# A change to a kernel

A Trainium2 kernel in raw Bass. Each change is traced through the code before it is run; then its result is given, and at the end why.

## The inputs

The reference program's inputs, by name, type and shape:

~~~text
x: float32 [6250, 128]
src: int32 [206250]
dst: int32 [206250]
edge_attr_64: float32 [206250, 64]
edge_weight: float32 [206250]
L0_gnn_Wk: float32 [128, 128]
L0_gnn_bk: float32 [128]
L0_gnn_Wm: float32 [128, 128]
L0_gnn_bm: float32 [128]
L0_gnn_Wq: float32 [128, 128]
L0_gnn_bq: float32 [128]
L0_gnn_W1: float32 [128, 128]
L0_gnn_b1: float32 [128]
L0_gnn_gamma: float32 [128]
L0_gnn_beta: float32 [128]
L0_gnn_W2: float32 [128, 128]
L0_gnn_b2: float32 [128]
L1_gnn_Wq: float32 [128, 128]
L1_gnn_bq: float32 [128]
L1_gnn_Wk: float32 [128, 128]
L1_gnn_bk: float32 [128]
L1_gnn_Wv: float32 [128, 128]
L1_gnn_bv: float32 [128]
L1_gnn_We: float32 [64, 8]
L1_gnn_be: float32 [8]
L1_gnn_Wo: float32 [128, 128]
L1_gnn_bo: float32 [128]
L2_gnn_W: float32 [4, 128, 32]
L2_gnn_a_src: float32 [4, 32, 1]
L2_gnn_a_dst: float32 [4, 32, 1]
L3_gnn_W1: float32 [128, 128]
L3_gnn_b1: float32 [128]
L3_gnn_W2: float32 [128, 128]
L3_gnn_b2: float32 [128]
~~~

## The kernel

This version passes the check below. Parts that the changes do not touch are left out, as marked.

~~~python
from contextlib import ExitStack
import concourse.bass as bass
from concourse import mybir
F32 = mybir.dt.float32
I32 = mybir.dt.int32
I16 = mybir.dt.int16
BF16 = mybir.dt.bfloat16
ALU = mybir.AluOpType
ACT = mybir.ActivationFunctionType
AX = mybir.AxisListType
P = 128
N, D, E = 6250, 128, 206250
EF = 64
BPG = 4
NG = -(-N // (P * BPG))
NB = NG * BPG
NPAD = NB * P
GN = BPG * P
T = 1612
EP = P * T
K = 13
IT = T // K
assert EP >= E and T % (2 * K) == 0
PADN = 6271
assert N <= PADN < NPAD
NN = PADN // P + 1
C = 2048
LOGC, LOGP = 11, 7
KE = 2 * K
# ... lines 30 to 48 left out
    def do(self, ins):
        self.did(ins)
        self.wait()
# ... lines 52 to 60 left out
def graph_layers_kernel(nc, A, out):
    with ExitStack() as ctx:
# ... lines 63 to 65 left out
        def S(name):
            if name not in sems:
                sems[name] = ctx.enter_context(nc.semaphore(name))
            return sems[name]
# ... lines 70 to 73 left out
        def line(v):
            return Line(v, S("line_steps"), line_total)
        def dram(name, shape, dt=F32):
            return nc.dram_tensor(name, shape, dt).ap()
# ... lines 78 to 85 left out
        xsb = sb("xsb", [P, NB, D])
        ident = sb("ident", [P, P])
        ones = sb("ones", [P, P])
        before = sb("before", [P, P])
        after = sb("after", [P, P])
# ... lines 91 to 99 left out
        b2_0 = sb("b2_0", [P, D])
# ... lines 101 to 110 left out
        oth_i = [sb(f"oth_i{o}", [P, T + 2 * K], I32) for o in range(2)]
        restart = [sb(f"restart{o}", [P, IT, K + 1], BF16) for o in range(2)]
        ew = sb("ew", [P, T])
        endix = [sb(f"endix{o}", [P, NB], I32) for o in range(2)]
        spos = [sb(f"spos{o}", [P, NB], I32) for o in range(2)]
# ... lines 116 to 120 left out
        WS = 264
        region = sb("region", [P, 2 * K * (WS + D)])
        rows_s = [region[:, b * K * WS:(b + 1) * K * WS].rearrange("p (t w) -> p t w", w=WS) for b in range(2)]
        rows_d = [region[:, 2 * K * WS + b * K * D:2 * K * WS + (b + 1) * K * D].rearrange("p (t w) -> p t w", w=D) for b in range(2)]
        ix_s = [sb(f"ix_s{b}", [P, K], I32) for b in range(2)]
# ... lines 126 to 138 left out
        def w_view(n):
            a = work[:, at[0]:at[0] + n]
            at[0] += n
            assert at[0] <= WORK
# ... lines 143 to 153 left out
        def spare(a, n):
            assert a + n <= NEAR_K
# ... lines 156 to 164 left out
        X = region[:, 0:C]
        Y = region[:, C:2 * C]
        eid_i = region[:, 2 * C:3 * C].bitcast(I32)
        HT = T // 2
        raw_src = region[:, 0:T].bitcast(I32)
        raw_dst = region[:, 2 * C:2 * C + T].bitcast(I32)
        same = region[:, 0:T]
        cmp_n = region[:, C:2 * C]
        seg_i = region[:, 3 * C:3 * C + T].bitcast(I32)
        segf = [region[:, C:C + T], region[:, 3 * C + T:3 * C + 2 * T]]
        seg16 = [region[:, 2 * C:2 * C + HT], region[:, 3 * C + 2 * T:3 * C + 2 * T + HT]]
        unread_signs = [a.bitcast(BF16) for a in seg16]
        dst_rows = [region[:, a:a + HT].bitcast(I16) for a in (2 * C, 2 * C + HT, 3 * C, 3 * C + HT)]
        near_all = region[:, 0:NPAD].rearrange("p (j d) -> p j d", d=D)
        h3_all = near_all
        nid_i = sb("nid_i", [P, NB], I32)
        part_i = sb("part_i", [P, 8], I32)
        diag2 = sb("diag2", [P, 2, P])
        end_rows = [sb(f"end_rows{o}", [P, 2 * P]) for o in range(2)]
        ends_i = sb("ends_i", [P, 2], I32)
        ends_f = sb("ends_f", [P, 2])
# ... lines 186 to 188 left out
        NB2 = IT // 2
        assert NB2 >= NB
        nt_c = [sb(f"nt_c{o}", [P, NB2 + 1]) for o in range(2)]
        nt_q = [sb(f"nt_q{o}", [P, NB]) for o in range(2)]
# ... lines 193 to 195 left out
        hT_all = region[:, 0:NPAD]
        hst = sb("hst", [P, BPG, D])
        hst2 = sb("hst2", [P, BPG, D])
# ... lines 199 to 203 left out
        ln_a = sb("ln_a", [P, 4, NB])
        nt_f = sb("nt_f", [P, 3, NB])
        stat = sb("stat", [P, NB, 2, H0])
# ... lines 207 to 215 left out
        def ends(q):
            return work[:, 2048:2048 + NB * q.W].rearrange("p (j w) -> p j w", w=q.W)
        tabs2 = [tab, region[:, NPAD:NPAD + BPG * 3 * D].rearrange("p (j w) -> p j w", w=3 * D)]
        unread = work[:, 3 * C:3 * C + NPAD].rearrange("p (j d) -> p j d", d=D)
        tab_flat = tab[:, :, :].rearrange("p j w -> p (j w)")
        tab_m = [tab_flat[:, b * GN:(b + 1) * GN].rearrange("p (j d) -> p j d", d=D) for b in range(2)]
        src_rows = [work[:, 0:HT].bitcast(I16), work[:, HT:2 * HT].bitcast(I16), region[:, 2 * C + HT:2 * C + 2 * HT].bitcast(I16),
                    region[:, 3 * C + 2 * T:3 * C + 2 * T + HT].bitcast(I16), tab_flat[:, 0:HT].bitcast(I16)]
        pays = [pay0, hst2[:, :, :].rearrange("p j d -> p (j d)")[:, 0:KP * PW].rearrange("p (t w) -> p t w", w=PW)]
        payT = hst[:, :, :].rearrange("p j d -> p (j d)")[:, 0:PT * P].rearrange("p (k r) -> p k r", r=P)
        psrow_src = [stat[:, :, :, :].rearrange("p j a h -> p (j a h)")[:, b * K * 12:(b + 1) * K * 12] for b in range(2)]
        keys_dram = dram("keys_in", [2, P, C])
        sorted_dram = dram("keys_sorted", [2, P * C])
        pay_dram = dram("payload", [EP, PW])
        paya_dram = dram("payload_by_dst", [EP, PW])
        q0_t = dram("q0", [NN * P, D])
        k0_t = dram("k0", [NN * P, D])
        qm0_t = dram("qm0", [NN * P, 264])
        q1_t = dram("q1", [NN * P, D])
        kv1_t = dram("kv1", [NN * P, 2 * D])
        h2_t = dram("h2", [NN * P, D + 4])
        ed2_t = dram("ed2", [NN * P, 4])
        x3_t = dram("x3", [NN * P, D])
        keyrow_t = [dram(f"keyrow{o}", [P, T], I16) for o in range(2)]
        qxb_t = dram("start_rows_by_src", [EP + NPAD, D])
        qxa_t = dram("start_rows_by_dst", [EP + NPAD, D])
        edx_t = dram("start_ed2", [EP + NPAD, 4])
        class Pass:
            def __init__(self, name, H, dh, soft, tabs, tabd, near, W):
                self.name, self.H, self.dh, self.soft = name, H, dh, soft
                self.tabs, self.tabd, self.near, self.W = tabs, tabd, near, W
# ... lines 247 to 250 left out
                self.ps = dram(f"state_{name}", [EP + 1, W])
# ... lines 252 to 268 left out
            def on(self, what, value):
                return self.s(what), value + self.base(what)
# ... lines 271 to 274 left out
        P3 = Pass("p3", 1, D, False, x3_t, None, None, D)
# ... lines 276 to 290 left out
        P3.steps, P3.needs = 3, [("j3_out", 16 * NG)]
# ... lines 292 to 301 left out
        def constants_pool(g):
# ... lines 303 to 309 left out
            g.iota(nid_i[:, :], [[P, NB]], base=0, channel_multiplier=1).then_inc(S("consts"), 1)
# ... lines 311 to 327 left out
        def zeros_sp(sp, a, z):
            sp.dma_start(qxb_t[0:EP, :].rearrange("(p r c) w -> p r (c w)", p=P, c=4)[:, a:z, :],
                         zero_t[:, :].unsqueeze(1).to_broadcast([P, z - a, 4 * D])).then_inc(S("zeroed"), 16)
        def zeros_ed_sp(sp):
            c = T // 13
            sp.dma_start(edx_t[0:EP, :].rearrange("(p r c) w -> p r (c w)", p=P, c=c),
                         zero_t[:, 0:4 * c].unsqueeze(1).to_broadcast([P, 13, 4 * c])).then_inc(S("zeroed"), 16)
        def zeros_chunk_sp(sp, i):
            c = 2 * K // 2
            sp.dma_start(qxa_t[0:EP, :].rearrange("(p r) w -> p (r w)", p=P)[:, bass.ds(i * (2 * K * D), 2 * K * D)].rearrange("p (r w) -> p r w", w=2 * D),
                         zero_t[:, 0:2 * D].unsqueeze(1).to_broadcast([P, c, 2 * D])).then_inc(S("zeroed_a"), 16)
        def padding_dve(v):
            nc.vector.memset(X.bitcast(I32), PADN).then_inc(S("padded"), 1)
            nc.vector.memset(Y.bitcast(I32), PADN).then_inc(S("padded"), 1)
            nc.vector.memset(xsb[:, N // P:NB, :], 0.0).then_inc(S("padded"), 1)
            nc.vector.memset(next_i[:, :], PADN).then_inc(S("padded"), 1)
            nc.vector.memset(eps_t[:, :], EPS).then_inc(S("padded"), 1)
            nc.vector.memset(ctz[:, :], 0.0).then_inc(S("dummies"), 1)
            for o in range(2):
                nc.vector.memset(oth_i[o][:, T:T + 2 * K], 0).then_inc(S("dummies"), 1)
# ... lines 348 to 353 left out
            nc.vector.memset(seg_i[PAD_ROW:P, PAD_COL:T], PADN).then_inc(S("dummies"), 1)
            nc.vector.memset(oth_i[1][PAD_ROW:P, PAD_COL:T], PADN).then_inc(S("dummies"), 1)
# ... lines 356 to 363 left out
            nc.vector.memset(hst2[:, :, :], 0.0).then_inc(S("dummies"), 1)
# ... lines 365 to 375 left out
        def loads_sp(sp):
# ... lines 377 to 383 left out
            full, rest = E // C, E % C
# ... lines 385 to 387 left out
            for name, dst in (("src", X), ("dst", Y)):
                d = dst.bitcast(I32)
                sp.dma_start(d[0:full, :], A[name][0:full * C].rearrange("(p c) -> p c", c=C)).then_inc(S("ends_in"), 16)
                sp.dma_start(d[full:full + 1, 0:rest], A[name][full * C:E].rearrange("(p c) -> p c", p=1)).then_inc(S("ends_in"), 16)
            whole = N // P
            sp.dma_start(xsb[:, 0:whole, :], A["x"][0:whole * P, :].rearrange("(j p) w -> p j w", p=P)).then_inc(S("x_in"), 16)
            sp.dma_start(xsb[0:N - whole * P, whole, :], A["x"][whole * P:N, :]).then_inc(S("x_in"), 16)
# ... lines 395 to 497 left out
        def sort_dve(v, o):
# ... lines 499 to 540 left out
            for lp in range(1, LOGP + 1):
# ... lines 542 to 548 left out
                if lp > 1:
                    for y in range(2):
                        to, a = turn_quarters(b.oth, y), turn_quarters(b.cur, y)
                        order((to[:, 0], to[:, 1]), a[:, 0], a[:, 1])
# ... lines 553 to 566 left out
            assert q.k == SORT_STEPS, (q.k, SORT_STEPS)
            assert b.cur is SORTED_AT
# ... lines 569 to 571 left out
        def sort_act(act, o, lp):
            for back in range(2):
                turn = 2 * (lp - 1) + back
                for h in range(2):
                    act.wait_ge(S("sort_turns"), o * SORT_TURNS + 2 * turn + (2 if back and lp == 1 else h + 1))
                    if back:
                        to, a = turn_quarter(uppers, 2 + h), turn_quarter(sum_ps, 2 + h)
                    else:
                        to, a = pairs(turn_half(uppers, h), lp - 1)[1], pairs(turn_half(sum_ps, h), lp - 1)[1]
                    nc.scalar.copy(to, a).then_inc(S("sort_uppers"), 1)
# ... lines 582 to 594 left out
        def sort_sp(sp, o):
            if o:
                sp.dma_start(X, keys_dram[1]).then_inc(S("sort_in"), 16)
            else:
                zeros_ed_sp(sp)
                zeros_sp(sp, 0, ZERO_FIRST)
                proj0_sp(sp)
                zeros_sp(sp, ZERO_FIRST + NG * ZERO_BETWEEN, ZERO_ROWS)
            sp.wait_ge(S("sort_steps"), (o + 1) * SORT_STEPS)
            sp.dma_start(sorted_dram[o, :].rearrange("(p c) -> p c", c=C), SORTED_AT).then_inc(S("sort_out"), 16)
            sp.wait_ge(S("sort_out"), o * 16 + 16)
        PER = 2 * BPG
        def proj_on(nm, what, value):
            before = "j1 j2 j3".split().index(nm)
            return S("proj_" + what), value + before * (NG + (what in ("tr", "ht")))
        def norm_dve(v, nm, g, q=None):
            n = nb(g)
            q = q or Seq(v, S(nm + "_steps"), g * PER)
            mv = ln_mv[:, g % 2]
            for j in range(n):
                q.did(nc.vector.bn_stats(out=ln_stat[:, j, :], in_=xsb[:, g * BPG + j, :]))
# ... lines 616 to 620 left out
        def factors_dve(v, nm, g):
            q = line(v)
            factor, shift = blocks(ln_a[:, 2, :], g), blocks(ln_a[:, 0, :], g)
            v.wait_ge(*proj_on(nm, "sqrt", g + 1))
# ... lines 625 to 627 left out
        def sqrt_act(act, nm, g):
            act.wait_ge(*proj_on(nm, "var", g + 1))
            nc.scalar.activation(blocks(ln_a[:, 3, :], g), ln_mv[:, g % 2, 0:nb(g), 1], ACT.Sqrt, bias=eps_t[:, 0:1]).then_inc(S("proj_sqrt"), 1)
        def norm_act(act, nm, g):
            act.wait_ge(*proj_on(nm, "scale", g + 1))
            if nm != "j3":
                act.wait_ge(*proj_on(nm, "tr", g + 1))
            for j in range(nb(g)):
                k = g * BPG + j
                to = h3_all[:, k, :] if nm == "j3" else hst[:, j, :]
                ins = nc.scalar.activation(to, xsb[:, k, :], ACT.Relu, scale=ln_a[:, 2, k:k + 1], bias=ln_a[:, 0, k:k + 1])
            ins.then_inc(S("proj_norm"), 1)
        def take_dve(v, nm, ncol, g):
            n, b = nb(g), g % 2
            v.wait_ge(*proj_on(nm, "mm", g + 1))
# ... lines 643 to 645 left out
            to = tabs2[b][:, 0:n, 0:ncol]
            if nm == "j1":
                ins = nc.vector.tensor_tensor(to, psB[:, 0:n, 0:ncol], bcat1[:, :].unsqueeze(1).to_broadcast([P, n, ncol]), ALU.add)
            else:
                ins = nc.vector.tensor_copy(to, psB[:, 0:n, 0:ncol])
            ins.then_inc(S("proj_tab"), 1)
        def proj_turn_pe(pe, nm, g):
            pe.wait_ge(*proj_on(nm, "norm", g + 1))
            pe.wait_ge(*proj_on(nm, "ht", g + 1))
# ... lines 655 to 657 left out
        def proj_pe(pe, nm, w, ncol, g):
            pe.wait_ge(*proj_on(nm, "ht", g + 2))
            if g:
                pe.wait_ge(*proj_on(nm, "tab", g))
# ... lines 662 to 664 left out
        def proj_act(act, nm, g):
            sqrt_act(act, nm, g)
            norm_act(act, nm, g)
            act.wait_ge(*proj_on(nm, "tr", g + 2))
            nc.scalar.copy(hT[:, 1, 0:nb(g) * P], psA[:, 0:nb(g) * P]).then_inc(S("proj_ht"), 1)
        def proj_sp(sp, nm, tabs):
            for g in range(NG):
                sp.wait_ge(*proj_on(nm, "norm" if nm == "j3" else "tab", g + 1))
                for t, a, z in tabs:
                    src = blocks(h3_all, g) if nm == "j3" else tabs2[g % 2][:, 0:nb(g), a:z]
                    sp.dma_start(rows_of(t, g), src).then_inc(S("j3_out" if nm == "j3" else f"{nm}_out{g % 2}"), 16)
        def beside_sort_dve(v):
            flag_dve(v)
            q = line(v)
            v.wait_ge(S("act_made"), 2 * NB + 2)
# ... lines 680 to 686 left out
        def norm0_act(act):
            act.wait_ge(S("dummies"), DUMMIES)
            act.wait_ge(S("x_in"), 32)
            for j in range(NB):
                nc.scalar.activation(unread[:, j, :], xsb[:, j, :], ACT.Identity, accum_out=ln_a[:, 0, j:j + 1]).then_inc(S("act_made"), 1)
            act.wait_ge(S("act_made"), NB)
            nc.scalar.mul(ln_a[:, 1, :], ln_a[:, 0, :], -1.0 / D).then_inc(S("act_made"), 1)
            act.wait_ge(S("act_made"), NB + 1)
# ... lines 695 to 697 left out
            act.wait_ge(S("act_made"), 2 * NB + 1)
# ... lines 699 to 730 left out
        def proj0_sort_pe(pe):
            pe.wait_ge(S("act_made"), 2 * NB + 5)
# ... lines 733 to 764 left out
        def scatter_pool(g_, nm, a, z, t):
            for g in range(NG):
                g_.wait_ge(*proj_on(nm, "tab", g + 1))
# ... lines 768 to 771 left out
        def edges_in(sp, what, sem):
            full, rest = E // T, E % T
            for name, dst in what:
                for a, z in ((0, full // 16 * 16), (full // 16 * 16, full)):
                    sp.dma_start(dst[a:z, 0:T], A[name][a * T:z * T].rearrange("(p t) -> p t", t=T)).then_inc(sem, 16)
                sp.dma_start(dst[full:full + 1, 0:rest], A[name][full * T:E].rearrange("(p t) -> p t", p=1)).then_inc(sem, 16)
# ... lines 778 to 780 left out
        def dst_act(act, again):
# ... lines 782 to 786 left out
            def do(ins):
                did(ins)
                act.wait_ge(S("dst_steps"), steps[0])
# ... lines 790 to 811 left out
            assert steps[0] == base + DST_STEPS, steps
# ... lines 813 to 817 left out
        def dst_pool(g_, again):
# ... lines 819 to 821 left out
            for j in range(NN):
                if j >= 4:
                    g_.wait_ge(S("nt_counted"), again * NN + j - 3)
                g_.indirect_dma_start(dst_rows[j % 4], None, keyrow_t[1], bass.IndirectOffsetOnAxis(ap=nt_i[1][:, j:j + 1], axis=0))\
# ... lines 826 to 837 left out
        def again_dve(v):
# ... lines 839 to 843 left out
            q.do(nc.vector.tensor_scalar(oth_i[1][:, 0:T], raw_dst, 0x3FFFF, 0, ALU.bitwise_and, ALU.bitwise_or))
# ... lines 845 to 850 left out
            act.sem_inc(S("dst_steps"), DST_STEPS)
            act.sem_inc(S("nt_counted"), NN)
        PARTS = [0, 4, 12, 28, 44, NN]
        ROWS_LEAD = 2
        DST_AT = 3
        def src_sp(sp):
            sp.dma_start(raw_src, sorted_dram[0, 0:EP].bitcast(I32).rearrange("(p t) -> p t", t=T)).then_inc(S("raw_in"), 16)
            sp.wait_ge(S("tables_made"), 2)
            sp.dma_start(keyrow_t[0], seg16[0].bitcast(I16)).then_inc(S("keyrow_out"), 16)
        def src_pe(pe):
            pe.wait_ge(S("tables_made"), 1)
            nc.tensor.matmul(psC[:, 0:2 * P], ones[:, :], diag2[:, :, :].rearrange("p a b -> p (a b)"), start=True, stop=True).then_inc(S("ends_rows"), 1)
# ... lines 863 to 878 left out
        def src_pool(g_):
# ... lines 880 to 882 left out
            for g in range(NG + ROWS_LEAD):
                if g < NG:
                    for j in range(g * BPG, g * BPG + nb(g)):
# ... lines 886 to 890 left out
                        g_.indirect_dma_start(src_rows[j % 5], None, keyrow_t[0], bass.IndirectOffsetOnAxis(ap=nt_i[0][:, j:j + 1], axis=0))\
# ... lines 892 to 894 left out
                if g >= ROWS_LEAD:
                    k = g - ROWS_LEAD
                    g_.wait_ge(S("nodes_ready"), k + 1)
                    for j in range(k * BPG, k * BPG + nb(k)):
                        g_.indirect_dma_start(qxb_t, bass.IndirectOffsetOnAxis(ap=spos[0][:, j:j + 1], axis=0), near_qk[:, 0, j, :], None).then_inc(S("spread_out"), 16)
        def spread_dst_pool(g_):
            g_.wait_ge(S("zeroed_a"), 16 * (IT // 2))
            for j in range(NN):
                g_.indirect_dma_start(qxa_t, bass.IndirectOffsetOnAxis(ap=spos[1][:, j:j + 1], axis=0), near_qk[:, 1, j, :], None).then_inc(S("spread_out"), 16)
# ... lines 904 to 918 left out
            q.do(nc.vector.tensor_scalar(endix[o][:, a:z], t, float(EP), None, ALU.add))
        def src_dve(v):
            q = line(v)
            v.wait_ge(S("nt_counted"), 2 * NN)
            v.wait_ge(S("dst_steps"), 2 * DST_STEPS)
            proj0_wait(v)
            bias_dve(v, b2_0, q)
            v.wait_ge(S("raw_in"), 32)
            for h in range(2):
                c = h * (T - 1)
                q.did(nc.vector.tensor_scalar(ends_i[:, h:h + 1], raw_src[:, c:c + 1], 13, 0x1FFF, ALU.logical_shift_right, ALU.bitwise_and))
            q.wait()
            q.do(nc.vector.tensor_copy(ends_f[:, :], ends_i[:, :]))
# ... lines 932 to 940 left out
            def parts(i):
                a, z = PARTS[i], PARTS[i + 1]
                n = z - a
                to = cmp_n[:, 0:n * P].rearrange("p (j r) -> p j r", r=P)
                q.do(nc.vector.tensor_tensor(to, end_rows[0][:, 0:P].unsqueeze(1).to_broadcast([P, n, P]),
                                             nid[:, a:z].unsqueeze(2).to_broadcast([P, n, P]), ALU.is_le))
                q.do(nc.vector.tensor_reduce(nt_q[0][:, a:z], to, AX.X, ALU.add))
# ... lines 948 to 950 left out
            def rest_of_keys():
                q.did(nc.vector.tensor_copy(head_i[0][:, :], seg_i[:, 0:1]))
                q.did(nc.vector.tensor_scalar(oth_i[0][:, 0:T], raw_src, 0x1FFF, 0, ALU.bitwise_and, ALU.bitwise_or))
                q.do(nc.vector.tensor_copy(segf[0], seg_i))
            def counts():
                q.do(nc.vector.tensor_tensor_scan(cnt[:, :], same, ones[:, 0:1].to_broadcast([P, T]), 0.0, ALU.mult, ALU.add))
# ... lines 957 to 985 left out
        def payload_in(sp, c):
# ... lines 987 to 989 left out
            r0 = c * (P * KE)
# ... lines 991 to 996 left out
            for j, (a, z, k) in enumerate(parts):
# ... lines 998 to 1001 left out
                sp.dma_start(attrs[b][a:z, 0:k, :], A["edge_attr_64"][bass.ds(r, n), :].rearrange("(p t) w -> p t w", t=k)).then_inc(done, 16)
                sp.dma_start(pcol_i[b][a:z, 0:k], A["src"][bass.ds(r, n)].rearrange("(p t) -> p t", t=k)).then_inc(done, 16)
                sp.dma_start(pcol_f[b][a:z, 0:k], A["edge_weight"][bass.ds(r, n)].rearrange("(p t) -> p t", t=k)).then_inc(done, 16)
        def payload_out(sp, c):
            sp.wait_ge(S("pay_made"), c + 1)
            for t in (pay_dram, paya_dram):
                sp.dma_start(t[bass.ds(c * (P * KE), P * KE), :].rearrange("(p t) w -> p (t w)", t=KE), pays[c % 2][:, 0:KE, :].rearrange("p t w -> p (t w)")).then_inc(S(f"pay_out{c % 2}"), 16)
# ... lines 1009 to 1056 left out
        def paysort_pool(g_):
            for b in range(2):
                g_.wait_ge(S(f"pay_out{b}"), 16 * NPAY)
            with g_.Fori(0, IT // 2) as i:
                for b in range(2):
# ... lines 1062 to 1064 left out
                    g_.tensor_copy(ix_s[b][:, :], oth_i[1][:, bass.ds(i * (2 * K) + b * K, K)]).then_inc(S(f"paya_ix{b}"), 1)
                    g_.wait_ge(S(f"paya_ix{b}"), i + 1)
                    g_.sem_inc(S("pool_go"), 1)
                    for k in range(K):
                        g_.indirect_dma_start(pay[b][:, k, :], None, pay_dram, bass.IndirectOffsetOnAxis(ap=ix_s[b][:, k:k + 1], axis=0))\
                          .then_inc(S(f"paya_in{b}"), 16)
        def paysort_dve(v):
            for b in range(2):
                v.sem_inc(S(f"paya_cols{b}"), 1)
            with v.Fori(0, IT // 2) as i:
                for b in range(2):
                    v.wait_ge(S(f"paya_in{b}"), i * (16 * K) + 16 * K)
                    cols = bass.ds(i * (2 * K) + b * K, K)
                    nc.vector.tensor_copy(oth_i[1][:, cols], pay[b][:, :, 0]).then_inc(S(f"paya_cols{b}"), 1)
                    nc.vector.tensor_copy(ew[:, cols], pay[b][:, :, 1]).then_inc(S(f"paya_cols{b}"), 1)
            for b in range(2):
                v.wait_ge(S(f"paya_cols{b}"), IT + 1)
# ... lines 1082 to 1084 left out
        def paysort_sp(sp):
            for b in range(2):
                sp.sem_inc(S(f"paya_out{b}"), 16)
            with sp.Fori(0, IT // 2) as i:
                for b in range(2):
                    sp.wait_ge(S(f"paya_in{b}"), i * (16 * K) + 16 * K)
                    sp.dma_start(paya_dram.rearrange("(p t) w -> p t w", t=T)[:, bass.ds(i * (2 * K) + b * K, K), :],
                                 pay[b][:, :, :]).then_inc(S(f"paya_out{b}"), 16)
            for b in range(2):
                sp.wait_ge(S(f"paya_out{b}"), 16 * (IT // 2) + 16)
        def pass_pool(g_, q):
            wd_s = q.tabs.shape[1]
            for nm in q.needs:
                g_.wait_ge(S(nm[0]), nm[1])
            if q.near is not None:
                g_.indirect_dma_start(head[:, 0:q.HF], None, q.tabd, bass.IndirectOffsetOnAxis(ap=head_i[q.o][:, 0:1], axis=0)).then_inc(q.s("head_in"), 16)
            with g_.Fori(0, IT // 2) as i:
                for b in range(2):
                    g_.wait_ge(*q.on(f"free{b}", i + 1))
                    if q is P1:
                        g_.wait_ge(q.own(f"next{b}"), i + 1)
                    g_.sem_inc(S("pool_go"), 1)
                    for k in range(K):
                        g_.indirect_dma_start(rows_s[b][:, k, 0:wd_s], None, q.tabs, bass.IndirectOffsetOnAxis(ap=ix_s[b][:, k:k + 1], axis=0))\
                          .then_inc(q.own(f"rows{b}"), 16)
        def heads(t, q):
            return t[:, 0:q.H, :]
        def f_by_t(a, f):
            return a[:, 0:f * (K + 1)].rearrange("p (f t) -> p f t", t=K + 1)
        def head_rows(q, at=0):
            base = near_ps[:, D * (K + 1):] if q is PB else sum_ps[:, HEADS_AT:]
            return base[:, at:at + q.H * (K + 1)].rearrange("p (h t) -> p h t", t=K + 1)
        def weights_at(q, b):
            if q is P3:
                return near_ps[:, b * 512:b * 512 + K]
            return sum_ps[:, HEADS_AT:HEADS_AT + q.H * K].rearrange("p (h t) -> p h t", t=K)
        def decay_at(q, b):
            return q.abig if q is PB or q is P3 and b else q.bv
        def terms(q):
            return f_by_t(q.bv if q is PB else sum_ps, q.F)
        def pass_dve(v, q):
# ... lines 1126 to 1139 left out
            for b in range(2):
                nc.vector.tensor_copy(ix_s[b][:, :], oth_i[q.o][:, b * K:(b + 1) * K]).then_inc(q.s(f"free{b}"), 1)
            def hold_rows(n):
                v.wait_ge(*q.on("made", n * q.made + q.made))
                m = HF * (K + 1)
                nc.vector.tensor_tensor_scan(near_ps[:, 0:m], near_ps[:, 0:m], q.zt[:, 0:m], 0.0, ALU.mult, ALU.add).then_inc(q.s("held"), 1)
            def half(i, b, last):
                c = Seq(v, q.s("steps"), q.base("steps") + b * q.steps, i, 2 * q.steps)
                t0 = i * (2 * K) + b * K
                cols = bass.ds(t0, K)
                rs, rd = rows_s[b], rows_d[b]
                n = i * 2 + b
                s = head_rows(q)[:, :, 1:K + 1]
                def carried():
                    v.wait_ge(*q.on("carried", n + 1))
                def leave():
                    if q is P1:
# ... lines 1157 to 1159 left out
                    c.did(nc.vector.tensor_copy(ix_s[b][:, :], oth_i[q.o][:, bass.ds(t0 + 2 * K, K)]))
# ... lines 1161 to 1165 left out
                if q in (PB, PA, P1):
                    nc.vector.tensor_tensor(q.prod, rs[:, :, 0:D], hv[:, :, 1:K + 1].rearrange("p f t -> p t f"), ALU.mult).then_inc(q.s("dotted"), 1)
# ... lines 1168 to 1173 left out
                if q is PA:
                    c.wait()
                    c.did(nc.vector.tensor_tensor(heads(ww, q), s, rs[:, :, 2 * D:2 * D + H].rearrange("p t h -> p h t"), ALU.subtract))
# ... lines 1177 to 1182 left out
                if q is P2:
                    sums = heads(s_max, q)[:, :, 1:K + 1]
                    nc.vector.tensor_tensor(sums, rs[:, :, D:D + H].rearrange("p t h -> p h t"), hv[:, :, 1:K + 1], ALU.add).then_inc(q.s("dotted"), 1)
# ... lines 1186 to 1188 left out
                if q.soft:
# ... lines 1190 to 1197 left out
                    else:
                        c.did(nc.vector.tensor_copy(rsh[:, :, 1:K + 1], restart[q.o][:, bass.ds(n, 1), 1:K + 1].to_broadcast([P, H, K])))
                    v.wait_ge(*q.on("laid", n + 1))
# ... lines 1201 to 1206 left out
                if q.soft or q is PA:
# ... lines 1208 to 1211 left out
                    elif q.early:
                        maxima_dve(v, q, line(v))
# ... lines 1214 to 1217 left out
                if q is P3:
                    carried()
                    c.did(nc.vector.tensor_tensor(bvv[:, :, 1:K + 1].rearrange("p f t -> p t f"), rs[:, :, 0:D],
                                                  w.unsqueeze(2).to_broadcast([P, K, D]), ALU.mult))
                elif q is PA:
                    c.do(nc.vector.tensor_tensor(w, w, rs[:, :, 2 * D + H:2 * D + 2 * H].rearrange("p t h -> p h t"), ALU.mult))
                    c.did(nc.vector.tensor_tensor(bvh[:, :, :, 1:K + 1].rearrange("p h j t -> p t h j"), rs[:, :, D:2 * D].rearrange("p t (h j) -> p t h j", h=H),
# ... lines 1225 to 1232 left out
                if not q.soft:
                    v.wait_ge(*q.on("laid", n + 1))
# ... lines 1235 to 1251 left out
        def near_start_act(act, q, i, b):
            n = i * 2 + b
            if isinstance(i, int) and i == 0 and b == 0:
                act.wait_ge(*q.on("head_in", 16))
                nc.scalar.copy(f_by_t(q.zt, q.HF)[:, :, 0:1], head[:, 0:q.HF].unsqueeze(2)).then_inc(q.s("made"), 1)
# ... lines 1257 to 1260 left out
            nc.scalar.activation(f_by_t(near_ps, q.HF), restart[q.o][:, bass.ds(n, 1), :].to_broadcast([P, q.HF, K + 1]), ACT.Exp).then_inc(q.s("made"), 1)
# ... lines 1262 to 1264 left out
        def restarts_act(act, q, n):
            nc.scalar.copy(heads(rst, q)[:, :, 1:K + 1], restart[q.o][:, bass.ds(n, 1), 1:K + 1].to_broadcast([P, q.H, K])).then_inc(q.own("restarts"), 1)
        def next_rows_act(act, q, i, b):
            nc.scalar.copy(ix_s[b][:, :], oth_i[q.o][:, bass.ds(i * (2 * K) + b * K + 2 * K, K)]).then_inc(q.own(f"next{b}"), 1)
        def weighted_act(act, q, i, b):
            nc.scalar.copy(weights_at(q, b), cnt[:, bass.ds(i * (2 * K) + b * K, K)]).then_inc(q.s("made"), 1)
            plain_decay_act(act, q, i, b).then_inc(q.s("made"), 1)
        def pass_act(act, q):
            H, dh, F, W = q.H, q.dh, q.F, q.W
            act.sem_inc(q.s("laid"), 1)
# ... lines 1275 to 1278 left out
            def two(i, last):
                for b in range(2):
# ... lines 1281 to 1288 left out
                    if q.soft:
# ... lines 1290 to 1292 left out
                        nc.scalar.activation(f_by_t(decay_at(q, b), F).rearrange("p (h j) t -> p h j t", h=H),
                                             heads(dd, q).unsqueeze(2).to_broadcast([P, H, dh + 1, K + 1]), ACT.Exp).then_inc(q.s("decay"), 1)
# ... lines 1295 to 1318 left out
                    ins.then_inc(q.s("laid"), 1)
                    act.wait_ge(*q.on("laid", n + 2))
                    act.sem_inc(q.s(f"laid{b}"), 1)
# ... lines 1322 to 1337 left out
        def pass_store(sp, q, i, b):
            sp.wait_ge(*q.on(f"laid{b}", i + 1))
# ... lines 1340 to 1345 left out
        def near_load(sp, q, i, b):
            sp.dma_start(rows_d[b][:, :, :].rearrange("p t w -> p (t w)")[:, 0:K * q.HF],
                         q.near[0:EP, :].rearrange("(p t) w -> p (t w)", t=T)[:, bass.ds(i * (2 * K * q.HF) + b * K * q.HF, K * q.HF)]).then_inc(q.s(f"near_in{b}"), 16)
# ... lines 1349 to 1389 left out
        def carry_dve(v, q):
# ... lines 1391 to 1393 left out
            if not q.early:
                v.wait_ge(*q.on("laid", IT + 1))
# ... lines 1396 to 1435 left out
        def carry_pool(g_, q):
            for b in range(2):
                g_.wait_ge(*q.on(f"sent{b}", 16 * (IT // 2) + 16))
            at = bass.IndirectOffsetOnAxis(ap=patch_i[q.o][:, 0:1], axis=0)
            g_.indirect_dma_start(prow[:, 0:q.W], None, q.ps, at).then_inc(q.s("prow_in"), 16)
            g_.wait_ge(*q.on("patched", 1))
            g_.indirect_dma_start(q.ps, at, prow[:, 0:q.W], None).then_inc(q.s("prow_out"), 16)
# ... lines 1443 to 1473 left out
        def ends_pool(g_, q):
            g_.wait_ge(*q.on("prow_out", 16))
            g_.wait_ge(S("dummy_rows"), 16 * NDUMMY)
            for g in range(NG + 1):
                if g < NG:
                    for j in range(g * BPG, g * BPG + nb(g)):
                        g_.indirect_dma_start(ends(q)[:, j, :], None, q.ps, bass.IndirectOffsetOnAxis(ap=endix[q.o][:, j:j + 1], axis=0))\
# ... lines 1481 to 1491 left out
        def stats_dve(v):
            q = PB
            for g in range(NG):
# ... lines 1495 to 1498 left out
                to = blocks(stat, g)
                c.did(nc.vector.tensor_copy(to[:, :, 0, :], e[:, :, q.F:n]))
                c.do(nc.vector.tensor_tensor(to[:, :, 1, :], mx4[:, 1, 0:nb(g), 0:H0], e[:, :, n:n + 1].to_broadcast([P, nb(g), H0]), ALU.mult))
            v.sem_inc(S("stats_done"), 1)
        def stats_sp(sp):
            for g in range(NG):
                sp.wait_ge(S("stats_steps"), g * 4 + 4)
                sp.dma_start(rows_of(qm0_t, g)[:, :, 2 * D:2 * D + 2 * H0],
                             blocks(stat, g).rearrange("p j a h -> p j (a h)")).then_inc(S("qm_out"), 16)
        def bias_dve(v, b, q=None):
            (q or line(v)).do(nc.vector.tensor_tensor(xsb[:, :, :], xsb[:, :, :], b[:, :].unsqueeze(1).to_broadcast([P, NB, D]), ALU.add))
        def end0_dve(v):
            c = line(v)
            for g in range(NG):
                v.wait_ge(S("e0_hid"), g + 1)
                c.did(nc.vector.bn_stats(out=bn_stat[:, g, :], in_=hT_all[:, g * GN:min(N, (g + 1) * GN)]))
# ... lines 1515 to 1523 left out
            def add(g):
                v.wait_ge(S("e0_mm"), g + 1)
                xg = blocks(xsb, g)
                nc.vector.tensor_tensor(xg, xg, psC[:, 0:nb(g) * P].rearrange("p (j d) -> p j d", d=D), ALU.add).then_inc(S("e0_added"), 1)
                v.wait_ge(S("e0_added"), g + 1)
            def group_bias(g):
                xg = blocks(xsb, g)
                c.do(nc.vector.tensor_tensor(xg, xg, bo_1[:, :].unsqueeze(1).to_broadcast([P, nb(g), D]), ALU.add))
# ... lines 1532 to 1596 left out
        vals = zero_t[:, :].rearrange("p (j d) -> p j d", d=D)
        def end1_dve(v):
            def values(g):
                c = Seq(v, S("e1_steps"), g * 3)
                values_dve(v, P1, g, c, vals, lambda: v.wait_ge(S("end_tr"), g + 1))
# ... lines 1602 to 1618 left out
        def end2_dve(v):
            for g in range(NG):
                c = Seq(v, S("j3_steps"), g * E2)
                values_dve(v, P2, g, c, hst2[:, :, :], lambda: None)
                xg = blocks(xsb, g)
                c.do(nc.vector.tensor_tensor(xg, xg, hst2[:, 0:nb(g), :], ALU.add))
                norm_dve(v, "j3", g, c)
                if g:
                    factors_dve(v, "j3", g - 1)
            factors_dve(v, "j3", NG - 1)
        def end2_act(act):
            for g in range(NG):
                sqrt_act(act, "j3", g)
                if g:
                    norm_act(act, "j3", g - 1)
            norm_act(act, "j3", NG - 1)
        def end1_pe(pe):
            def turn(g):
                pe.wait_ge(S("e1_steps"), g * 3 + 3)
                for j in range(nb(g)):
                    ins = nc.tensor.transpose(psD[:, j * P:(j + 1) * P], vals[:, j, :], ident[:, :])
# ... lines 1640 to 1670 left out
        def weights3_pe(pe):
# ... lines 1672 to 1674 left out
                ins = nc.tensor.transpose(psA[:, j * P:(j + 1) * P], w3raw[:, j, :], ident[:, :])
            ins.then_inc(S("pe_made"), 1)
            pe.wait_ge(S("act_made"), 2 * NB + 3)
        def weights3_act(act):
            act.wait_ge(S("pe_made"), 2)
            nc.scalar.copy(w3t[:, :, :].rearrange("p a b -> p (a b)"), psA[:, 0:2 * P]).then_inc(S("act_made"), 1)
        def end3_dve(v):
            q = P3
            q3 = line(v)
            q3.do(nc.vector.tensor_tensor(b3[:, 0, :], b3[:, 0, :], b3[:, 1, :], ALU.add))
            v.wait_ge(S("h3_in"), 16)
            def factors(g):
                c = Seq(v, S("e3_factors"), 2 * g)
                n = nb(g)
                v.wait_ge(*q.on("ends_ready", g + 1))
                v.wait_ge(S("end_tr"), g + (NG + 1))
                h = blocks(h3_all, g)
                c.did(nc.vector.tensor_tensor(hst[:, 0:n, :], group_of(q, g), h, ALU.add))
                c.did(nc.vector.tensor_tensor(tab[:, 0:n, 0:D], group_of(q, g), h, ALU.mult))
            def finish(g):
                c = Seq(v, S("e3_out"), 3 * g)
                n = nb(g)
                to = hst2[:, 0:n, :]
                v.wait_ge(S("end_mm"), g + (NG + 1))
                if g:
                    v.wait_ge(S("y_out"), 16 * g)
                c.do(nc.vector.tensor_tensor(to, psB[:, 2, 0:n * P].rearrange("p (j d) -> p j d", d=D),
                                             b3[:, 0, :].unsqueeze(1).to_broadcast([P, n, D]), ALU.add))
                c.do(nc.vector.scalar_tensor_tensor(out=to, in0=to, scalar=0.2, in1=to, op0=ALU.mult, op1=ALU.max))
                c.did(nc.vector.tensor_tensor(to, to, blocks(xsb, g), ALU.add))
            for g in range(NG):
                factors(g)
# ... lines 1707 to 1723 left out
        def end3_act(act):
            for g in range(NG):
                n = nb(g) * P
                act.wait_ge(S("end_tr"), g + (NG + 2))
                nc.scalar.copy(hT[:, :, 0:n], psB[:, 0:2, 0:n]).then_inc(S("end_at"), 1)
        def end3_sp(sp):
            sp.wait_ge(S("j3_out"), 16 * NG)
            sp.wait_ge(*P3.on("laid", IT + 1))
            sp.dma_start(h3_all[:, 0:NN, :], x3_t[0:NN * P, :].rearrange("(j p) w -> p j w", p=P)).then_inc(S("h3_in"), 16)
            for g in range(NG):
                sp.wait_ge(S("e3_out"), g * 3 + 3)
                r0 = g * GN
                whole, rest = min(BPG, (N - r0) // P), (N - r0) % P
                if whole:
                    sp.dma_start(out[r0:r0 + whole * P, :].rearrange("(j p) w -> p j w", p=P), hst2[:, 0:whole, :]).then_inc(S("y_out"), 16)
# ... lines 1739 to 1744 stand in the diff
            loads_sp(sp)
            keys_sp(sp)
            sort_sp(sp, 0)
# ... lines 1748 to 1762 left out
                weights_sp(sp)
            proj_sp(sp, "j1", [(q1_t, 0, D), (kv1_t, D, 3 * D)])
            pass_sp(sp, P1)
# ... lines 1766 to 1771 stand in the diff
        def _(g_):
            constants_pool(g_)
# ... lines 1774 to 1794 left out
            pass_pool(g_, P3)
            carry_pool(g_, P3)
            ends_pool(g_, P3)
        @block.vector
        def _(v):
# ... lines 1800 to 1802 left out
            with v.If(unsorted(v) > 0):
                sort_dve(v, 1)
                again_dve(v)
            src_dve(v)
            pass_dve(v, PB)
            carry_dve(v, PB)
            stats_dve(v)
            with v.If(unsorted(v) > 0):
                paysort_dve(v)
            with v.If(unsorted(v) < 1):
                nc.vector.memset(ew[PAD_ROW:P, PAD_COL:T], 0.0).then_inc(S("ew_padded"), 1)
            v.sem_inc(S("edges_ready"), 1)
# ... lines 1815 to 1825 left out
            pass_dve(v, P3)
            carry_dve(v, P3)
            end3_dve(v)
        @block.scalar
        def _(act):
# ... lines 1831 to 1852 left out
            pass_act(act, P3)
            carry_act(act, P3)
            end3_act(act)
        @block.tensor
        def _(pe):
# ... lines 1858 to 1873 left out
            carry_pe(pe, P3)
# ... lines 1875 to 1895 left out
~~~

## The check

Each version is built for the chip and then run in the instruction-level simulator with its race detector on. The run must end, and the outputs must be finite and agree with the reference within bounds. A version can fail by a data race, a semaphore race, a deadlock, NaN or inf, wrong values, a read of memory that it has not written, or a refusal by the build. The simulator fills memory that was never written with NaN and refuses most reads of bytes that still belong to an earlier tile.

## Change 1, to the kernel above

~~~diff
--- before.py
+++ after.py
@@ -1739,6 +1739,14 @@
                 if whole < BPG and rest:
                     sp.dma_start(out[r0 + whole * P:N, :], hst2[0:rest, whole, :]).then_inc(S("y_out"), 16)
             sp.wait_ge(S("y_out"), 16 * NG)
+        pre_t = dram("ahead", [IT // 4, P, D])
+        def ahead_sp(sp):
+            sp.wait_ge(S("j3_out"), 16 * NG)
+            with sp.Fori(0, 4) as j:
+                for r in range(2):
+                    regs = sp.value_load(oth_i[1][r:r + 1, bass.ds(j * 52 + 12, 1)], min_val=0, max_val=PADN)
+                    sp.dma_start(pre_t[bass.ds(j, 1), r, :], x3_t[bass.ds(regs, 1), :]).then_inc(S("y_out"), 16)
+            sp.wait_ge(S("y_out"), 16 * 8)
         block = ctx.enter_context(nc.Block())
         @block.sync
         def _(sp):
@@ -1766,6 +1774,7 @@
             proj_sp(sp, "j2", [(h2_t, 0, D + 4), (ed2_t, D + 4, D + 8)])
             pass_sp(sp, P2)
             proj_sp(sp, "j3", [(x3_t, 0, D)])
+            ahead_sp(sp)
             pass_sp(sp, P3)
             end3_sp(sp)
         @block.gpsimd
~~~

### Trace

1. Hunk 1 adds the DRAM tensor `pre_t` with shape [IT // 4, P, D], and `ahead_sp`. That function waits on `j3_out`, loads two registers a trip from `oth_i[1]`, copies rows of `x3_t` into `pre_t`, increments `y_out` by 16 per DMA, and waits `y_out` at 128. Hunk 2 calls it on SP between `proj_sp(sp, "j3", ...)` and `pass_sp(sp, P3)`.

2. Shapes. T = 1612 and K = 13 give IT = 124, so `pre_t` is [31, 128, 128]. The trips j = 0, 1, 2, 3 write `pre_t[j, r, :]` for r = 0 and 1, each a [1, 128] row. The source `x3_t[bass.ds(regs, 1), :]` is also [1, 128]. The eight destinations differ and both sides are fp32 DRAM. A copy issued from SP without a cast is legal on that queue. Nothing reads `pre_t` afterwards.

3. Are the register loads in bounds? The columns are j * 52 + 12 = 12, 64, 116 and 168, all below T, and the rows are 0 and 1. `oth_i[1]` holds other-end node ids. In the re-sorted case it first holds `raw_dst` masked with 0x3FFFF, then `paysort_dve` replaces it with payload column 0. Padding uses PADN = 6271. NN = 6271 // 128 + 1 = 49, so `x3_t` has 6272 rows and 6271 is its last. The bounds hold.

4. Is `oth_i[1]` written before SP reads it? Its writers come in the edge preparation and in `paysort_dve`, whose copies DVE waits for at `paya_cols` = IT + 1. SP arrives after the j3 projection, whose `proj_norm` waits follow ACT and DVE work of all the earlier passes. The printed P3 code only reads `oth_i`. Some setup lines are left out, but no printed line rewrites it here.

5. Is `x3_t` landed? N = 6250 and GN = 512 give NG = 13. `sp.wait_ge(S("j3_out"), 16 * NG)` asks for 208, one full 16 from each j3 DMA. The Trainium skill's DMA page says a full count means that all data has landed, so this closes the read after write.

6. Does SP hang at its new wait? There are 4 trips of 2 DMAs at 16 each, giving 128, which equals `16 * 8`. The wait is met with no help from another engine.

7. Who else uses `y_out`? `end3_sp` increments it once per output DMA, and `end3_dve` guards reuse of `hst2` with `if g: v.wait_ge(S("y_out"), 16 * g)`. In the former kernel the semaphore stood at 0 when end3 began. Now it stands at 128. Are the guards still guards?

8. For g = 0, `finish(0)` fills `hst2` in three DVE operations on `e3_out`, SP passes `e3_out >= 3` and issues the DMA from `hst2[:, 0:4, :]` to `out[0:512]`. For g = 1, DVE needs `y_out >= 16`. The value is already 128 from the row copies, so the wait passes whether or not DMA 0 has read `hst2`.

9. Does another wait before `finish(1)` order it? Its other printed wait is `end_mm >= 1 + 14`, fed by PE, which depends on factors, `end_tr` and `end_at` work. No printed link in that chain follows completion of the output DMA. The following `c.do(tensor_tensor(to, psB..., b3...))` writes `hst2[:, 0:4, :]`, exactly the bytes DMA 0 may still read. The `e3_out` wait orders SP after DVE only, not DVE after the DMA.

10. Middle and last trips. At g = 8 the guard asks for 128, still met by the row copies alone. At g = 9 it asks for 144, one arbitrary output completion among several in flight. At g = 12 it asks for 192, only 64 above the offset. The last group has 106 rows, so there are 13 output DMAs in all, and the final wait of 208 is met with only 80 of their 208 counted. The skill's DMA page warns that shared counts from DMAs in flight do not prove one of them landed. This is a semaphore ambiguity too, but it appears only from g = 9.

11. Could the row copies themselves be the first semaphore race? Their eight increments are all collected by SP at 128 before `h3_in` is issued, and DVE waits `h3_in` before finish. They are ordered before DVE's first `y_out` wait, so the value met there is certain.

12. Ranking: the unordered write of `hst2` in `finish(1)` against the read by output DMA 0 exists on every schedule and comes first. Ambiguous counts at g = 9 and the early final wait come later. Wrong output rows would be a consequence of the same overlap. The forecast is a data race on `hst2`.

Verdict before the run: it fails with a data race (chance of passing: 4 in 100).

### Result

The version failed with a data race.

~~~text
RaceCondition: Single-core race (core 0)
WRITE(hst2) without proper synchronization with prior op READ(hst2) that updates y_out to 144, but this WRITE only waited on y_out >= 128. The prior op is SDMA packets on HWDGE queue of SP (qSPDynamicHW) engines 0,1,2,3,4,5,6,7,8,9,10,11,12,13,14,15 (#1829 on engine 0).
Prior Instruction I-3475 :  SP DMACopy wait:S[e3_out]>=3 out=[dt.float32@out_0_dram_set:[[128, 128], [16384, 4], [1, 128]]] in=[dt.float32@hst2_set:[[512, 128], [128, 4], [1, 128]]] queue=qSPDynamicHW mode=Copy oob_is_err=True cce_op=AluOpType.bypass single_packet=False ant_dge_precooked=True  update:S[y_out]+=16
Current Instruction I-25475 : DVE TensorTensor wait:S[y_out]>=16 out=[dt.float32@hst2_set:[[512, 128], [1, 512]]] in=[dt.float32@psB_set+1024:[[2048, 128], [1, 512]], dt.float32@b3_set:[[256, 128], [0, 4], [1, 128]]] op=AluOpType.add  update:S[e3_out]++1
~~~

## Trying a fix

Step 8 found this fault. The DVE write of `hst2` waits only for `y_out` 16, the eight row copies already left 128, and the output DMA that reads `hst2` raises it to 144. The copies need another count; `j3_out` serves, because every printed wait on it stops at 208.

~~~diff
--- before.py
+++ after.py
@@ -1746,6 +1746,6 @@
                 for r in range(2):
                     regs = sp.value_load(oth_i[1][r:r + 1, bass.ds(j * 52 + 12, 1)], min_val=0, max_val=PADN)
-                    sp.dma_start(pre_t[bass.ds(j, 1), r, :], x3_t[bass.ds(regs, 1), :]).then_inc(S("y_out"), 16)
-            sp.wait_ge(S("y_out"), 16 * 8)
+                    sp.dma_start(pre_t[bass.ds(j, 1), r, :], x3_t[bass.ds(regs, 1), :]).then_inc(S("j3_out"), 16)
+            sp.wait_ge(S("j3_out"), 16 * NG + 16 * 8)
         block = ctx.enter_context(nc.Block())
         @block.sync
~~~

`y_out` starts end3 at 0 again, so every `16 * g` guard and the final 208 count output DMAs only. `j3_out` goes from 208 to 336. Its new increments follow SP's wait for 208, hence follow all increments that the Pool wait for 208 counts, so they should not race with it. The remaining risks are a left-out user of `j3_out` and a fault hidden after `finish(1)`; both look small. Chance of passing: 90 in 100.

The patched version passed the check.

The pass confirms that the `hst2` race is gone and that the new `j3_out` increments race with no wait in the simulated run; the patched version was not run on a chip. The patch cures the fault: `y_out` again counts output DMAs alone. It gives up nothing of the change, since the eight row copies and SP's wait for them stay. The two edited lines were tested together only. No other printed place needs mending.

## Why change 1 failed

Before the change `y_out` stood at 0 when end3 began, so a count of 16 meant that output DMA 0 was complete. The rule comes from the code's arithmetic and from the Trainium skill's DMA page, which makes the full increment the evidence that a DMA has finished. Nothing else printed holds the DVE back, so a chip could store rows of group 1 in place of group 0's; not run.

The trace in hindsight. The forecast was right, and steps 7 to 9 decided it. The recount of step 10 holds: 13 output DMAs add 208 to the 128, so the final wait of 208 needs 80 of them. Step 4 rests on left-out setup lines for `oth_i[1]`. The patched version keeps the register loads and the row copies and passes, which settles the doubts of steps 3 to 5 for this simulation. Step 6 holds as well: the message shows the first output DMA, which SP issues only after its wait for 128. Step 10's second fault, shared counts met by the wrong DMAs, has no run of its own; the patched version drops the offset on `y_out` by counting the row copies on `j3_out`.

To carry over. When an added instruction increments a semaphore that others already wait on, recount every later absolute wait on it from the new starting value. Where the added increments can land before the old ones, a wait that they alone satisfy no longer guards what it did, and one that they satisfy in part asks for too few of the old increments.
